# A change to a kernel

A Trainium2 kernel in Tile. Each change is traced through the code before it is run; then its result is given, and at the end why.

## The inputs

From the reference program:

~~~python
kernel_name = 'mk_gnn_preln_d2_gnn_r16_0e59d2'
~~~

The reference program's inputs, by name, type and shape:

~~~text
x: float32 [3125, 256]
src: int32 [103125]
dst: int32 [103125]
edge_type_8: int32 [103125]
L0_gnn_W0: float32 [8, 256, 256]
L0_gnn_b0: float32 [256]
L0_gnn_W1: float32 [8, 256, 256]
L0_gnn_b1: float32 [256]
L1_gnn_W_nb: float32 [256, 256]
L1_gnn_b_nb: float32 [256]
L1_gnn_W_self: float32 [256, 256]
L1_gnn_b_self: float32 [256]
~~~

## The kernel

This version passes the check below. Parts that the changes do not touch are left out, as marked.

~~~python
import math
from contextlib import ExitStack
import concourse.bass as bass
import concourse.tile as tile
from concourse import mybir
from concourse._compat import with_exitstack
F32 = mybir.dt.float32
FR = mybir.dt.float32r
BF = mybir.dt.bfloat16
I32 = mybir.dt.int32
I16 = mybir.dt.int16
U8 = mybir.dt.uint8
AF = mybir.ActivationFunctionType
OP = mybir.AluOpType
AX = mybir.AxisListType
PSUM = bass.MemoryType.PSUM
DRAM = bass.MemoryType.DRAM
N = 3125
D = 256
R = 8
E = 103125
NT = 25
NP = NT * 128
NJ = 806
EP = NJ * 128
EPS = 1e-5
GN = 6
GC = 2
CAP = GC * 128
AB = 3
OT = 21 * GN
NG = 174 * AB
GW = NT * GN
GM = 128
NDA = 3
NDB = 3
SN = 2
SC = 3
NS = NDB * 128 // SN
NK = NT * R
SW = NK * SN
SQ = 32
ABOVE = 40.0
BELOW = 75.0
SHIFT = 10.0
TINY = 1e-36
ROUND = 12582912.0
BIG = 3.0e38
BLOCKS = [4, 4, 4, 4, 4, 2, 3]
GB = 14
AHEAD = 6
LAG = 5
SPLIT_A = 0.35
SPLIT_B = 0.45
SPLIT_L = 0.0
LATE = 100
AF_AHEAD = 4
def _slack(q):
    return 5.0 * math.sqrt(1e5 * max(q * (1.0 - q), 0.0)) / 33.0 + 4.0
def _chunk_range(j):
    e0, e1 = 128 * j, 128 * j + 127
    lo = e0 / 33.0 - _slack(e0 / E)
    hi = e1 / 33.0 + _slack(min(e1 / E, 1.0))
    return max(int(math.floor(lo)), 0), min(int(math.ceil(hi)), N)
JSA, JSB = (next(j for j in range(NJ) if _chunk_range(j)[1] >= 128 * n) for n in (NDA, NDB))
def _windows():
    ws = []
    j = JSA
    while j < NJ:
        lo, hi = _chunk_range(j)
        t = lo // 128
        pure = hi <= 128 * t + 127
        base = 128 * t if pure else min(lo, NP - 128)
        k = j
        while k < NJ and not (k > j and k == JSB):
# ... lines 76 to 78 left out
            k += 1
        ws.append((base, _chunk_range(k - 1)[1], j, k))
        j = k
    return ws
WINDOWS = _windows()
def _start_range(node):
    c = 33.0 * node
    q = min(c / E, 1.0)
    s = 5.0 * math.sqrt(1e5 * q * (1.0 - q)) + 64.0
    return max(int((c - s) // 128), 0), min(int((c + s) // 128) + 1, NJ)
GROUPS = [(GN * g, EP - CAP) for g in range(NG)] + [(SN * g, EP - 128) for g in range(NS)]
def _batches():
    out = []
    for g0, n, per, stride, size in ((0, NG, 2, 3, 29), (NG, NS, 4, 2, 32)):
        for a in range(0, n // per, size):
            b = min(size, n // per - a)
            lo, hi = [], []
            for i in range(b):
                for u in range(per):
                    j0, j1 = _start_range(GROUPS[g0 + (a + i) * per + u][0])
                    lo.append(j0 - stride * i)
                    hi.append(j1 - stride * i)
            out.append((g0 + a * per, b, per, stride, min(lo), max(hi) - min(lo)))
    return out
BATCHES = _batches()
PADC = 16
BASE = [128.0 * (j0 + stride * i) for _, b, per, stride, j0, _ in BATCHES for i in range(b) for _ in range(per)]
@with_exitstack
def gnn_kernel(ctx: ExitStack, tc, x, src_c, dst_c, et_c, src_r, dst_r, et_r, base, W0, b0, W1, b1,
               WnT, bn, WsT, bs, out):
    nc = tc.nc
    cst = ctx.enter_context(tc.tile_pool(name="cst", bufs=1))
    dr = ctx.enter_context(tc.tile_pool(name="dr", bufs=1, space=DRAM))
    tab0 = dr.tile([N, R * D], F32, name="tab0")
    tab1 = dr.tile([N, R * D], F32, name="tab1")
    pairs = dr.tile([EP, 3], F32, name="pairs")
    adj = dr.tile([NT, 128, NT * OT], BF, name="adj")
    sel = dr.tile([128, NDB * 128 // SQ, NK * SQ], U8, name="sel")
    x1d = dr.tile([NP, D], F32, name="x1d")
    hd = dr.tile([NP, D], F32, name="hd")
    sd = dr.tile([NP, D], F32, name="sd")
    nbd = dr.tile([NP, D], F32, name="nbd")
    xwd = dr.tile([NP, 2 * D], F32, name="xwd")
    def bcast(ap, n):
        return bass.AP(tensor=ap.tensor, offset=ap.offset, ap=[[0, 128], [1, n]])
    iota = cst.tile([128, 128], F32, name="iota")
    shf = cst.tile([128, 384], F32, name="shf")
    ident = shf[:, 128:256]
    shift = cst.tile([128, 1], F32, name="shift")
    ones = cst.tile([128, 128], F32, name="ones")
    idx = cst.tile([128, NJ], I32, name="idx")
    dwf = cst.tile([128, NJ], F32, name="dwf")
    starts = cst.tile([1, len(GROUPS)], I32, name="starts")
    tests = cst.tile([128, 4], F32, name="tests")
    fi = cst.tile([1, 1], I32, name="fi")
    bt0 = cst.tile([128, 2, D], F32, name="bt0")
    bt1 = cst.tile([128, 2, D], F32, name="bt1")
    bsn = cst.tile([128, 2, D], F32, name="bsn")
    def split(pool, src, shape, tag):
        hi = pool.tile(shape, FR, name=tag + "h", tag=tag + "h")
        lo = pool.tile(shape, FR, name=tag + "l", tag=tag + "l")
        nc.scalar.copy(hi, src)
        nc.vector.tensor_tensor(lo, src, hi, op=OP.subtract)
        return hi, lo
    def split_slow(pool, src, shape, tag):
        hi = pool.tile(shape, FR, name=tag + "h", tag=tag + "h")
        lo = pool.tile(shape, FR, name=tag + "l", tag=tag + "l")
        nc.scalar.copy(hi, src)
        yield 0
        nc.vector.tensor_tensor(lo, src, hi, op=OP.subtract)
        return hi, lo
    def transposes(pt, h):
        for k in range(2):
            nc.tensor.transpose(pt[:, 128 * k:128 * k + 128], h[:, 128 * k:128 * k + 128], ident)
        return pt[:, 0:256].rearrange("p (k d) -> p k d", k=2)
    def products_in(ps, hT, W, c0, c1):
        th, tl = hT
        wh, wl = W
        for k in range(2):
            for i, (a, b) in enumerate(((th, wh), (th, wl), (tl, wh))):
                nc.tensor.matmul(ps, a[:, k, :], b[:, k, c0:c1], start=k == 0 and i == 0, stop=k == 1 and i == 2)
            yield 0.65
    def run(gen):
        for _ in gen:
            pass
    def stats(pool, xt, mv):
        st = pool.tile([128, 6], F32, name="st", tag="st")
        nc.vector.bn_stats(st, xt)
        nc.vector.bn_aggr(mv, st)
    def scales(pool, mv, n):
        va = pool.tile([128, n, 1], F32, name="va", tag=f"va{n}")
        nc.vector.tensor_scalar(va, mv[:, :, 1:2], EPS, None, op0=OP.add)
        rs = pool.tile([128, n, 1], F32, name="rs", tag=f"rs{n}")
# ... lines 172 to 174 left out
        er = pool.tile([128, n, 1], F32, name="er", tag=f"er{n}")
        nc.vector.tensor_tensor(er, rs, va, op=OP.mult)
        nc.vector.tensor_tensor(er, er, rs, op=OP.mult)
        nc.vector.tensor_scalar(er, er, -0.5, 1.5, op0=OP.mult, op1=OP.add)
        nc.vector.tensor_tensor(rs, rs, er, op=OP.mult)
        nm = pool.tile([128, n, 1], F32, name="nm", tag=f"nm{n}")
        nc.vector.scalar_tensor_tensor(nm, mv[:, :, 0:1], -1.0, rs, op0=OP.mult, op1=OP.mult)
        yield 0
        return rs, nm
    def layernorm_relu(pool, xt, h):
        mv = pool.tile([128, 1, 2], F32, name="mv", tag="mv")
        stats(pool, xt, mv[:, 0, :])
        yield 0
        rs, nm = yield from scales(pool, mv, 1)
        nc.scalar.activation(h, xt, AF.Relu, bias=nm[:, 0, :], scale=rs[:, 0, :])
        yield 0
    def weights(pool, raws, W, eng, parts):
        hi = pool.tile([128, 2, R * D], FR, name="Wh", tag="Wh")
        lo = pool.tile([128, 2, R * D], FR, name="Wl", tag="Wl")
        for r in range(R):
            c = slice(D * r, D * r + D)
            raw = []
            def load(raw=raw, r=r):
                raw.append(raws.tile([128, 2, D], F32, name="raww", tag="traw", bufs=3))
                eng.dma_start(raw[0], W[r].rearrange("(k i) o -> i k o", k=2))
            def part(raw=raw, c=c):
                nc.scalar.copy(hi[:, :, c], raw[0])
                nc.vector.tensor_tensor(lo[:, :, c], raw[0], hi[:, :, c], op=OP.subtract)
            parts.append((load, part))
        return hi, lo
    def weights_sn(pool, raws):
        hi = pool.tile([128, 2, 2 * D], FR, name="Sh", tag="Sh")
        lo = pool.tile([128, 2, 2 * D], FR, name="Sl", tag="Sl")
        for k in range(2):
            raw = raws.tile([128, 2, D], F32, name="rawsn", tag="traw", bufs=3)
            nc.sync.dma_start(raw[:, 0, :], WsT[128 * k:128 * k + 128, :])
            nc.sync.dma_start(raw[:, 1, :], WnT[128 * k:128 * k + 128, :])
            rw = raw.rearrange("p a o -> p (a o)")
            nc.scalar.copy(hi[:, k, :], rw)
            nc.vector.tensor_tensor(lo[:, k, :], rw, hi[:, k, :], op=OP.subtract)
        return hi, lo
    slots = []
    def acquire():
        while not slots:
            yield 0
        return slots.pop(0)
    def fresh(pool):
        def get():
            yield from ()
            return pool.tile([128, 512], F32, name="psT", tag="psT")
        return get
    gate = {"n": 0}
    def relation_rows(wk, get, put, hT, W, bt, tab, t, depth=3, eng=nc.scalar):
        p = min(128, N - 128 * t)
        done = None
        for q in range(R // 2):
# ... lines 231 to 235 left out
            pre = wk.tile([128, 512], F32, name="pre", tag="pre")
# ... lines 237 to 239 left out
            row = wk.tile([128, 512], F32, name="row", tag="row", bufs=depth)
# ... lines 241 to 248 left out
    per = main.enter_context(tc.tile_pool(name="per", bufs=1))
    bld = ExitStack()
    pb = bld.enter_context(tc.tile_pool(name="pb", bufs=1, side="right"))
    iotw = pb.tile([128, SW, SC], I16, name="iotw")
    iota2 = pb.tile([128, GW, AB * GC], I16, name="iota2")
    gbase = pb.tile([128, NG, 2], I16, name="gbase")
    sbase = pb.tile([128, NS, 2], F32, name="sbase")
    acnt = per.tile([128, NG // AB], F32, name="acnt")
    scnt = per.tile([128, NS], F32, name="scnt")
    nodeg = per.tile([128, NT], F32, name="nodeg")
    gbuf = [per.tile([128, D + 2], F32, name=f"g{i}") for i in range(GB)]
    def constants():
        for g in gbuf:
            nc.gpsimd.memset(g[:, D:D + 2], 1.0)
        nc.gpsimd.memset(shift, SHIFT)
        nc.gpsimd.iota(iotw, pattern=[[1, SW], [0, SC]], base=0, channel_multiplier=0)
        nc.gpsimd.iota(iota2, pattern=[[1, GW], [0, AB * GC]], base=0, channel_multiplier=0)
        nc.gpsimd.memset(gbase, 0.0)
        for g in range(0, NG, GM):
            nc.gpsimd.iota(gbase[:, g:min(g + GM, NG), 0], pattern=[[GW, min(GM, NG - g)]], base=0,
                           channel_multiplier=0)
        nc.gpsimd.memset(sbase, 0.0)
        nc.gpsimd.iota(sbase[:, :, 1], pattern=[[SW, NS]], base=0, channel_multiplier=0,
                       allow_small_or_imprecise_dtypes=True)
    with ExitStack() as es:
        w0 = es.enter_context(tc.tile_pool(name="w0", bufs=1))
        xk = es.enter_context(tc.tile_pool(name="xk", bufs=4))
        wk = es.enter_context(tc.tile_pool(name="wk0", bufs=3))
        sm = es.enter_context(tc.tile_pool(name="sm0", bufs=4))
        pp = es.enter_context(tc.tile_pool(name="prep", bufs=1))
        p_tp = es.enter_context(tc.tile_pool(name="p_tp0", bufs=2, space=PSUM))
        p_T = es.enter_context(tc.tile_pool(name="p_T0", bufs=5, space=PSUM))
        p_f = es.enter_context(tc.tile_pool(name="p_f", bufs=1, space=PSUM))
        dif = pp.tile([128, 384], F32, name="dif")
        nc.gpsimd.iota(dif, pattern=[[1, 384]], base=-128, channel_multiplier=-1,
                       allow_small_or_imprecise_dtypes=True)
        nc.vector.tensor_scalar(shf, dif, 0.0, None, op0=OP.is_equal)
        nc.gpsimd.memset(ones, 1.0)
        nc.gpsimd.iota(iota, pattern=[[1, 128]], base=0, channel_multiplier=0,
                       allow_small_or_imprecise_dtypes=True)
        XG = 4
        xts = {}
        mvs = {}
        coef = {}
        group = {t: (g, min(g + XG, NT)) if t else (0, 1) for g in range(1, NT, XG) for t in range(g, g + XG)}
        group[0] = (0, 1)
        def load_x(t0):
            t1 = group[t0][1]
            xg = xk.tile([128, XG, D], F32, name="xg", tag="xg")
            nc.sync.dma_start(xg[:, :t1 - t0, :], x[128 * t0:128 * t1, :].rearrange("(t p) d -> p t d", p=128))
            for t in range(t0, t1):
                xts[t] = xg[:, t - t0, :]
# ... lines 301 to 310 left out
        def measure(t):
            if t < NT:
                t0, t1 = group[t]
                if t == t0:
                    mvs[t0] = sm.tile([128, t1 - t0, 2], F32, name="mv", tag=f"mv{t1 - t0}")
                    if t > 0 and t1 < NT:
                        load_x(t1)
                stats(sm, xts[t], mvs[t0][:, t - t0, :])
                yield
                if t == t1 - 1:
                    coef[t0] = yield from scales(sm, mvs.pop(t0), t1 - t0)
        def normalize(t):
            if t < NT:
                t0 = group[t][0]
                rs, nm = coef[t0]
                hs[t] = wk.tile([128, D], F32, name="h", tag="h")
                nc.scalar.activation(hs[t], xts.pop(t), AF.Relu, bias=nm[:, t - t0, :], scale=rs[:, t - t0, :])
        def transpose_h(t):
            return transposes(p_tp.tile([128, 512], F32, name="pt", tag="tp"), hs.pop(t))
        ints = {}
        for nm in ("d", "s", "e", "dr", "sr", "er"):
            ints[nm] = pp.tile([128, NJ], I32, name="i" + nm)
        stb = pp.tile([1, len(GROUPS)], F32, name="stb")
        dcp = pp.tile([128, PADC + NJ + PADC], I16, name="dcp")
        dcf = pp.tile([128, NJ], F32, name="dcf")
        scr = pp.tile([128, NJ], F32, name="scr")
        nodes = pp.tile([128, len(GROUPS)], I16, name="nodes")
        cnt = pp.tile([128, len(GROUPS)], F32, name="cnt")
        pr = pp.tile([128, NJ, 3], F32, name="pr")
        t1 = pp.tile([128, NJ], F32, name="t1")
        t2 = pp.tile([128, NJ], F32, name="t2")
        t3 = pp.tile([128, NJ], F32, name="t3")
        t4 = pp.tile([128, NJ], F32, name="t4")
        fs = {nm: pp.tile([128, NJ], F32, name="f" + nm) for nm in ("dr", "sr", "er")}
        def load_edges():
            for nm, srcd in (("d", dst_c), ("s", src_c), ("e", et_c), ("dr", dst_r), ("sr", src_r), ("er", et_r)):
                nc.sync.dma_start(ints[nm], srcd)
            nc.sync.dma_start(stb, base)
            for bt, lb in ((bt1, (b1, b1)), (bsn, (bs, bn))):
                for k in range(2):
                    nc.sync.dma_start(bt[:, k, :], bcast(lb[k], D))
        def quotient(q, v, n):
            nc.gpsimd.tensor_scalar(q, v, 1.0 / n, (n - 1) / (2.0 * n), op0=OP.mult, op1=OP.subtract)
            nc.gpsimd.tensor_scalar(q, q, ROUND, ROUND, op0=OP.add, op1=OP.subtract)
        def affine(o, v, m, w):
            nc.gpsimd.tensor_scalar(t4, v, float(m), None, op0=OP.mult)
            nc.gpsimd.tensor_tensor(o, t4, w, op=OP.add)
        def keys():
            for nm in ("dr", "sr", "er"):
                nc.gpsimd.tensor_copy(fs[nm], ints[nm])
            quotient(t1, fs["sr"], 128)
            quotient(t2, fs["dr"], GN)
            quotient(t3, t2, GM)
            affine(pr[:, :, 1], t1, -128, fs["sr"])
            affine(t2, t2, GW - GN, fs["dr"])
            affine(t2, t3, -GW * GM, t2)
            affine(pr[:, :, 0], t1, GN, t2)
            quotient(t2, fs["dr"], SN)
            affine(t2, t2, SW - SN, fs["dr"])
            affine(t3, t1, R, fs["er"])
            affine(pr[:, :, 2], t3, SN, t2)
            nc.gpsimd.dma_start(pairs.rearrange("(p j) k -> p (j k)", p=128), pr.rearrange("p j k -> p (j k)"))
        def prepare():
            nc.vector.tensor_copy(dcp[:, PADC:PADC + NJ], ints["d"])
            yield
            nc.vector.tensor_copy(dcf, ints["d"])
            yield
            nc.vector.scalar_tensor_tensor(idx, ints["s"], 8.0, ints["e"], op0=OP.mult, op1=OP.add)
            yield
            for i, (lo, hi, j0, j1) in enumerate(WINDOWS):
                nc.vector.tensor_scalar(dwf[:, j0:j1], dcf[:, j0:j1], float(lo), None, op0=OP.subtract)
                if i % 6 == 5:
                    yield
            yield
            mm = pp.tile([128, 4], F32, name="mm")
            nc.vector.tensor_reduce(mm[:, 0:1], dwf[:, JSA:], AX.X, OP.max)
            yield
            nc.vector.tensor_reduce(mm[:, 1:2], dwf[:, JSA:], AX.X, OP.min)
            nc.vector.tensor_scalar(mm[:, 1:2], mm[:, 1:2], -1.0, 127.0, op0=OP.mult, op1=OP.add)
            yield
            for k, (j, n) in enumerate(((JSA, NDA), (JSB, NDB))):
                nc.vector.tensor_reduce(mm[:, 2 + k:3 + k], dcf[:, :j], AX.X, OP.max)
                nc.vector.tensor_scalar(mm[:, 2 + k:3 + k], mm[:, 2 + k:3 + k], 128.0 * (n - 1), None, op0=OP.subtract)
            nc.vector.tensor_reduce(tests[:, 0:1], mm, AX.X, OP.max)
            yield
            nc.vector.tensor_scalar(scr, dcf, 128.0 * NDB, None, op0=OP.is_lt, op1=OP.add, accum_out=tests[:, 1:2])
            yield
            for g, b, per, stride, j0, w in BATCHES:
                cmp = pp.tile([128, 1792], BF, name="cmp", tag="cmp", bufs=2)
                cv = cmp[:, :b * per * w].rearrange("p (b u w) -> p b u w", b=b, u=per)
                win = dcp[:, PADC + j0:PADC + j0 + 1]
                win = bass.AP(tensor=win.tensor, offset=win.offset, ap=[win.ap[0], [stride, b], [0, per], [1, w]])
                nv = nodes[:, g:g + b * per].rearrange("p (b u) -> p b u", b=b)
                nc.vector.tensor_tensor(cv, win, nv[:, :, :, None].to_broadcast([128, b, per, w]), op=OP.is_lt)
                yield
                nc.vector.tensor_reduce(cnt[:, g:g + b * per], cv.rearrange("p b u w -> p (b u) w"), AX.X, OP.add)
                yield
            for g0, g1 in ((0, 300), (300, NG), (NG, NG + NS)):
                pc = p_f.tile([1, 512], F32, name="pc", tag="pf")
                nc.tensor.matmul(pc[:, :g1 - g0], ones[:, 0:1], cnt[:, g0:g1], start=True, stop=True)
                yield
                nc.vector.tensor_tensor(stb[:, g0:g1], stb[:, g0:g1], pc[:, :g1 - g0], op=OP.add)
                nc.vector.tensor_scalar(starts[:, g0:g1], stb[:, g0:g1], float(GROUPS[g0][1]), 0.0,
                                        op0=OP.min, op1=OP.max)
                yield
        prep = prepare()
# ... lines 417 to 425 left out
        for t in range(NT):
# ... lines 427 to 429 left out
            for q in range(R // 2):
# ... lines 431 to 447 left out
                if t == 0 and q == 3:
                    load_edges()
                    constants()
                    nc.gpsimd.memset(dcp[:, :PADC], -1.0)
                    nc.gpsimd.memset(dcp[:, PADC + NJ:], 32767.0)
                    for g0, g1, step in ((0, NG, GN), (NG, NG + NS, SN)):
                        nc.gpsimd.iota(nodes[:, g0:g1], pattern=[[step, g1 - g0]], base=0, channel_multiplier=0)
                    keys()
                if t >= 2 and q % 2 == 1:
                    next(prep, None)
            run(norm)
            run(rows)
        run(prep)
    lay = main.enter_context(ExitStack())
    op_ = lay.enter_context(tc.tile_pool(name="oh", bufs=AHEAD + 4))
    wv = lay.enter_context(tc.tile_pool(name="wv", bufs=2))
    wk = lay.enter_context(tc.tile_pool(name="wk", bufs=2))
    sm = lay.enter_context(tc.tile_pool(name="sm", bufs=4))
    gs = lay.enter_context(tc.tile_pool(name="gs", bufs=3))
    ps_ = main.enter_context(tc.tile_pool(name="ps", bufs=1, space=PSUM))
    bank = [ps_.tile([128, 512], F32, name=f"bank{i}") for i in range(6)]
    dbank = [ps_.tile([128, 512], F32, name=f"dbank{i}") for i in range(2)]
    SUMS = bank[2:4]
    urgent = []
    later = []
    clock = {"credit": 0.0}
    def advance(queue):
        for g in list(queue):
            try:
                clock["credit"] -= next(g)
            except StopIteration:
                queue.remove(g)
    def drain(queue):
        while queue:
            tick()
    def tick():
        clock["credit"] = min(clock["credit"] + 1.0, 1.2)
        advance(urgent)
        while later and clock["credit"] > 0:
            head = later[:1]
            advance(head)
            if not head:
                later.pop(0)
    def aggregate(tab, wid, nd, js, frac, wsum, begin, done, after):
        tv = tab.rearrange("n (r o) -> (n r) o", o=D)
        wins = [w for w in WINDOWS if w[2] >= js]
        spans = [[t for t in range(nd, NT) if lo <= min(128 * t + 127, N) and hi >= 128 * t] for lo, hi, _, _ in wins]
        writes = {t: sum(t in s for s in spans) for t in range(nd, NT)}
        left = dict(writes)
# ... lines 497 to 504 left out
        def gather(j):
            if j < NJ:
                nc.gpsimd.indirect_dma_start(
                    out=gbuf[j % GB][:, 0:D], out_offset=None, in_=tv,
                    in_offset=bass.IndirectOffsetOnAxis(ap=idx[:, j:j + 1], axis=0))
        def one_hot(j):
            if j < NJ:
                hot[j] = op_.tile([128, 128], FR, name="oh", tag="oh")
                nc.vector.tensor_scalar(hot[j], iota, dwf[:, j:j + 1], None, op0=OP.is_equal)
        def upper(j):
            if j < NJ and cut[j]:
                gh = gs.tile([128, D + 2], FR, name="gh", tag="gh")
                nc.scalar.copy(gh[:, :wid], gbuf[j % GB][:, :wid])
                halves[j] = [gh]
        def lower(j):
            if j < NJ and cut[j]:
                gl = gs.tile([128, D], FR, name="gl", tag="gl")
                nc.vector.tensor_tensor(gl, gbuf[j % GB][:, 0:D], halves[j][0][:, 0:D], op=OP.subtract)
                halves[j].append(gl)
        copied = set()
        busy = {}
        open_ = set()
        def enter(t):
            while busy.get(t % 2, t) != t:
                yield 0
            if t % 2 not in busy:
                busy[t % 2] = t
                begin(t)
        def leave(t):
            left[t] -= 1
            if not left[t]:
                urgent.append(done(t, SUMS[t % 2], lambda t=t: busy.pop(t % 2)))
        fresh_ = set(range(nd, NT))
        def first_of(t):
            new = t in fresh_
            fresh_.discard(t)
            return new
        def window(w, pw):
# ... lines 543 to 546 left out
            wt = wv.tile([128, D + 2], F32, name="wt", tag="wt")
# ... lines 548 to 566 left out
        turn = []
        for w, (lo, hi, j0, j1) in enumerate(wins):
            pure = spans[w] == [lo // 128] and lo % 128 == 0
            if pure:
# ... lines 571 to 574 left out
            else:
                pw = wsum[len(turn) % 2]
                while len(turn) >= 2 and turn[-2] not in copied:
                    tick()
                turn.append(w)
            for j in range(j0, j1):
                gather(j + LAG)
                upper(j + 3)
                lower(j + 2)
                one_hot(j + AHEAD)
                oh = hot.pop(j)
                new = j == j0 if not pure else first_of(t)
                end = j == j1 - 1 and not (pure and left[t] > 1)
                if j in halves:
                    gh, gl = halves.pop(j)
# ... lines 590 to 599 left out
            else:
                urgent.append(window(w, pw))
        drain(urgent)
    def ramp(points):
        def due(j):
            for (a, x), (b, y) in zip(points, points[1:]):
                if j < b:
                    return x + (y - x) * max(j + 1 - a, 0) / (b - a)
            return points[-1][1]
        return due
    def paced(gen, due, n, state):
        while state[0] < n * due and state[0] <= n:
            state[0] += 1
            c = next(gen, None)
            if c is None:
                state[0] = n + 1
            else:
                clock["credit"] -= c
    def dense(dn, tab, nd, done):
# ... lines 619 to 624 left out
        def load(i):
            if i < len(units):
                u, q = units[i]
                p = min(128, N - 128 * u)
                if q == 0:
                    sraw[u] = dn.tile([128, nq, R, SQ], U8, name="sraw", tag="sraw")
                    nc.sync.dma_start(sraw[u].rearrange("p a k d -> p a (k d)"),
                                      sel[:, :nq, R * SQ * u:R * SQ * (u + 1)])
                raw[i] = dn.tile([128, 2, D], F32, name="traw", tag="traw", bufs=3)
                nc.sync.dma_start(raw[i][:p].rearrange("p k o -> p (k o)"),
                                  tab[128 * u:128 * u + p, 512 * q:512 * q + 512])
        def stage(i, step):
            if i >= len(units):
                return
            u, q = units[i]
            p = min(128, N - 128 * u)
            if step == 0:
                th = dn.tile([128, 2, D], FR, name="dth", tag="dth")
                nc.scalar.copy(th[:p], raw[i][:p])
                fr[i] = [th]
            elif step == 1:
                sf = dn.tile([128, 2, n], FR, name="dsf", tag="dsf")
# ... lines 647 to 649 left out
            elif step == 2:
                tl = dn.tile([128, 2, D], FR, name="dtl", tag="dtl")
                nc.vector.tensor_tensor(tl[:p], raw.pop(i)[:p], fr[i][0][:p], op=OP.subtract)
                fr[i].append(tl)
            else:
                load(i + 3)
# ... lines 656 to 674 left out
    DPIECES = 6 + 4 * (NT * R // 2) + 1
    with ExitStack() as es:
        rw = es.enter_context(tc.tile_pool(name="rw", bufs=2))
        w1 = es.enter_context(tc.tile_pool(name="w1", bufs=1))
        dn = es.enter_context(tc.tile_pool(name="dn", bufs=2))
        ag = es.enter_context(tc.tile_pool(name="ag", bufs=2))
        ab = es.enter_context(tc.tile_pool(name="ab", bufs=2))
# ... lines 682 to 687 left out
        def fetch(kind, n):
            size, c, g0, top = (SC, 1, NG, NS) if kind == "s" else (AB, GC, 0, NG)
            while ahead[kind] < min(n, top):
                g = ahead[kind]
                m = min(size, top - g)
                ahead[kind] += m
                pg = ag.tile([128, size, c, 3], F32, name="pg" + kind, tag="pg" + kind, bufs=5)
                fetched[kind, g // size] = pg
                _, sts = nc.values_load_multi_w_load_instructions(
                    starts[0:1, g0 + g:g0 + g + m], engines=[mybir.EngineType.SP], min_val=0,
                    max_val=GROUPS[g0 + g][1], skip_runtime_bounds_check_because="clamped on chip to this range")
                for i, st in enumerate(sts):
                    nc.sync.dma_start(pg[:, i].rearrange("p c k -> p (c k)"),
                                      pairs[bass.ds(st, 128 * c), :].rearrange("(p c) k -> p (c k)", c=c))
        def selection():
            hot = {}
            prep_ = {}
            def one_hots(b, step):
                if SC * b >= NS:
                    return
                n = min(SC, NS - SC * b)
                g = SC * b
                if step == 0:
                    fetch("s", g + 4 * SC)
                    pg = fetched.pop(("s", b))
                    vf = ag.tile([128, SC, 2], F32, name="vf", tag="vf")
                    nc.vector.tensor_tensor(vf[:, :n], pg[:, :n, 0, 1:3], sbase[:, g:g + n], op=OP.subtract)
                    vi = ag.tile([128, 2, SC], I16, name="vi", tag="vi")
                    nc.vector.tensor_scalar(vi[:, :, :n], vf[:, :n].rearrange("p g k -> p k g"), -1.0, float(SW),
                                            op0=OP.max, op1=OP.min)
                    ol = ag.tile([128, 128, SC], BF, name="ols", tag="ols")
                    nc.vector.tensor_tensor(ol[:, :, :n], iotw[:, 0:128, :n],
                                            vi[:, None, 0, :n].to_broadcast([128, 128, n]), op=OP.is_equal)
                    prep_[b] = (ol, vi)
                else:
                    ol, vi = prep_.pop(b)
                    ov = ag.tile([128, SW, SC], BF, name="ovs", tag="ovs")
# ... lines 725 to 737 left out
            for g in range(NS + 3):
# ... lines 739 to 742 left out
                if 0 < g <= NS:
                    q, r = divmod(g - 1, SQ // SN)
                    if r == 0:
                        sq = ab.tile([128, NK, SQ], U8, name="sq", tag="sq")
# ... lines 747 to 760 left out
        SPIECES = NS + 7
        def adjacency():
# ... lines 763 to 769 left out
            def one_hots(b, step):
                if b >= last:
                    return
                if step == 0:
                    fetch("a", AB * (b + 4))
                    pg = fetched.pop(("a", b))
                    vi = ag.tile([128, 2, AB, GC], I16, name="via", tag="via")
                    nc.vector.tensor_tensor(vi.rearrange("p k a c -> p a c k"), pg[:, :, :, 0:2],
                                            gbase[:, AB * b:AB * b + AB, None, :].to_broadcast([128, AB, GC, 2]),
                                            op=OP.subtract)
                    vi = vi.rearrange("p k a c -> p k (a c)")
                    ol = ag.tile([128, 128, AB * GC], BF, name="ola", tag="ola")
# ... lines 782 to 784 left out
                else:
                    ol, vi = prep_.pop(b)
                    ov = ag.tile([128, GW, AB * GC], BF, name="ova", tag="ova")
# ... lines 788 to 796 left out
            for b in range(last + 1):
# ... lines 798 to 801 left out
                if b > 0:
                    t, r = divmod(b - 1, per_t)
                    if r == 0:
                        at = ab.tile([128, NT, OT], BF, name="at", tag="at")
                        if t == NT - 1:
                            for u in range(NT):
                                nc.gpsimd.memset(at[:, u, GN * AB * (last - b + 1):], 0.0)
                    w = GN * AB
                    nc.scalar.activation(at[:, :, w * r:w * r + w].rearrange("p u (i d) -> p i u d", i=AB),
                                         ps.rearrange("p (i u d) -> p i u d", i=AB, d=GN),
                                         AF.Copy, accum_out=acnt[:, b - 1:b])
                    if r == per_t - 1 or b == last:
                        if t < nrow:
                            yield 0
                            pn = bank[5]
                            for u in range(0, NT, 4):
                                m = min(4, NT - u)
                                nc.tensor.matmul(pn[0:2, :m * OT], onesr, at[:, u:u + m, :].rearrange("p u d -> p (u d)"),
                                                 start=u == 0, stop=u + m == NT)
                            yield 1.5
                            nc.vector.tensor_reduce(drow[:, OT * t:OT * t + OT],
                                                    pn[0:1, :4 * OT].rearrange("p (u d) -> p d u", u=4), AX.X, OP.add)
                        store = [(t, h, at) for h in range(5)]
                one_hots(b + 1, 0)
# ... lines 826 to 843 left out
        APIECES = 2 * NG // AB + 2 * nrow + 16
        drow = per.tile([1, nrow * OT], F32, name="drow")
        onesr = per.tile([128, 2], BF, name="onesr")
        nc.vector.tensor_copy(onesr, ones[:, 0:2])
        def after_a(t, pc, free):
# ... lines 849 to 851 left out
            h1 = wk.tile([128, D], F32, name="h", tag="h")
# ... lines 853 to 860 left out
            hT = yield from split_slow(wk, pt, [128, 2, 128], "hT")
            slots.append(slot)
            yield 0
            yield from relation_rows(rw, acquire, slots.append, hT, W1s, bt1, tab1, t)
            gate["n"] -= 1
        def dense_rows(pd):
            hi = rw.tile([128, 2, NDA * 128], FR, name="dh", tag="dh", bufs=1)
            lo = rw.tile([128, 2, NDA * 128], FR, name="dl", tag="dl", bufs=1)
            for c in range(2):
                nc.scalar.copy(hi[:, c, :], pd[c])
            def gen():
                yield 0
                for c in range(2):
                    nc.vector.tensor_tensor(lo[:, c, :], pd[c], hi[:, c, :], op=OP.subtract)
                slots.append(dbank[0])
                yield 0
                for t in range(NDA):
                    c = slice(128 * t, 128 * t + 128)
                    yield from relation_rows(rw, acquire, slots.append, (hi[:, :, c], lo[:, :, c]), W1s, bt1, tab1, t)
            urgent.append(gen())
        slots.append(bank[4])
        gens = {"s": selection(), "a": adjacency(), "d": dense(dn, tab0, NDA, dense_rows)}
        cnts = {"s": [0], "a": [0], "d": [0]}
        jd = JSA + 150
        pace_s = ramp([(JSA, 0.0), (jd - 4, 1.0)])
        pace_d = ramp([(jd, 0.0), (NJ - 60, 1.0)])
        pace_a = ramp([(jd - 10, 0.0), (NJ - 20, 1.0)])
        def frac_a(j):
            return 0.0 if j < jd else SPLIT_A if j < NJ - LATE else SPLIT_L
        def after_chunk_a(j):
            if parts and j >= JSA + 4 and (j - JSA) % 3 == 0:
                parts.pop(0)[1]()
                if len(parts) >= 3:
                    parts[2][0]()
            if j < jd:
                paced(gens["s"], pace_s(j), SPIECES, cnts["s"])
            else:
                paced(gens["d"], pace_d(j), DPIECES, cnts["d"])
            paced(gens["a"], pace_a(j), APIECES, cnts["a"])
        aggregate(tab0, D + 2, NDA, JSA, frac_a, bank[0:2], lambda t: None, after_a,
                  after_chunk_a)
        for k in "sad":
            run(gens[k])
    bld.close()
    big = main.enter_context(tc.tile_pool(name="big", bufs=1))
    tbl = main.enter_context(tc.tile_pool(name="tbl", bufs=2))
    ek = main.enter_context(tc.tile_pool(name="ek", bufs=2))
    aq = main.enter_context(tc.tile_pool(name="aq", bufs=4))
    slots[:] = [bank[4]]
    wsum = [bank[0][:, 0:D], bank[0][:, D:]]
    JOBS = [bank[1], bank[5]]
    dns = ExitStack()
    dn = dns.enter_context(tc.tile_pool(name="dnb", bufs=2))
    Wsn = weights_sn(big, dn)
    acc = big.tile([128, NT, 512], F32, name="acc")
    M0 = big.tile([128, D], F32, name="M0")
    bsm = big.tile([128, D], F32, name="bsm")
    smax = big.tile([128, D], F32, name="smax")
    smin = big.tile([128, D], F32, name="smin")
    first = [sum(BLOCKS[:i]) for i in range(len(BLOCKS))]
    block_of = [i for i, n in enumerate(BLOCKS) for _ in range(n)]
    final = len(BLOCKS) - 1
    tabs = {}
# ... lines 924 to 927 left out
    def runs(us):
        out_ = []
        for i, u in enumerate(us):
            if out_ and out_[-1][0] + out_[-1][2] == u:
                out_[-1][2] += 1
            else:
                out_.append([u, i, 1])
        return out_
    def partial(b, av, po, fresh):
        th, tl = tabs[b]
        n = BLOCKS[b]
        for u in range(n):
            nc.tensor.matmul(po[:OT], av[:, u, :], th[:, u, :], start=fresh and u == 0, stop=False)
            nc.tensor.matmul(po[:OT], av[:, u, :], tl[:, u, :], start=False, stop=u == n - 1)
            yield 0.43
    def jobs(b):
        loaded = {}
        def load(t):
            if t < NT:
                a = aq.tile([128, max(BLOCKS), OT], BF, name="a", tag="a")
                loaded[t] = a
                for u, i, n in runs(members[b]):
                    nc.sync.dma_start(a[:, i:i + n, :].rearrange("p a b -> p (a b)"),
                                      adj[t, :, OT * u:OT * (u + n)])
        def convert(t):
            if t < NT:
                a = aq.tile([128, max(BLOCKS), OT], FR, name="ar", tag="ar", bufs=3)
                nc.scalar.copy(a[:, :BLOCKS[b], :], loaded[t][:, :BLOCKS[b], :])
                loaded[t] = a
# ... lines 957 to 975 left out
    def begin_b(t):
        xin[t] = wk.tile([128, D], F32, name="xt", tag="xt", bufs=4)
        nc.sync.dma_start(xin[t], x[128 * t:128 * t + 128, :])
    def after_b(t, get, free=None):
# ... lines 980 to 982 left out
        rows = slice(128 * t, 128 * t + 128)
        p = min(128, N - 128 * t)
        x1 = wk.tile([128, D], F32, name="x1", tag="x1")
        if callable(get):
# ... lines 987 to 989 left out
            nc.vector.tensor_tensor(x1, pc, xin.pop(t), op=OP.add)
            slots.append(slot)
        else:
            nc.vector.tensor_tensor(x1, get[:, 0:D], xin.pop(t), op=OP.add)
            free()
        h = wk.tile([128, D], F32, name="h", tag="h")
# ... lines 996 to 1001 left out
        xw = wk.tile([128, 2, D], F32, name="xw", tag="xw")
        nc.vector.scalar_tensor_tensor(xw[:, 0, :], h, nodeg[:, t:t + 1], x1, op0=OP.mult, op1=OP.add)
        yield 0.22
        hT = yield from split_slow(wk, pt, [128, 2, 128], "hT")
        slots.append(slot)
        yield 0
        slot = yield from acquire()
# ... lines 1009 to 1014 left out
        if i == 0:
            while prog["jobs"] < b - 1:
                yield 0
            tabs[b] = [tbl.tile([128, max(BLOCKS), 512], FR, name=n, tag=n) for n in ("th", "tl")]
        while b not in tabs:
            yield 0
        members[b].append(t)
        th, tl = tabs[b]
        sn = wk.tile([128, 2, D], F32, name="sn", tag="sn")
        s, nb = sn[:, 0, :], sn[:, 1, :]
        ex = ek.tile([128, 512], F32, name="ex", tag="ex")
        if pos == 0:
            nc.vector.tensor_tensor(s, ps[:, 0:D], bsn[:, 0, :], op=OP.add)
            pm = transposes(bank[5], s)
            mcol = ek.tile([128, 2], F32, name="mcol", tag="mcol")
            nc.vector.tensor_reduce(mcol, pm, AX.X, OP.max)
            for k in range(2):
                nc.vector.tensor_scalar(ex[:, 128 * k:128 * k + 128], ident, mcol[:, k:k + 1], None, op0=OP.mult)
            pM = bank[1][:, 0:D]
            nc.tensor.matmul(pM, ones, ex[:, 0:D], start=True, stop=True)
            nc.scalar.copy(M0, pM)
            nc.vector.tensor_tensor(bsm, bsn[:, 0, :], M0, op=OP.subtract)
        nc.vector.tensor_tensor(ex[:, 0:D], ps[:, 0:D], bsm, op=OP.add)
        nc.vector.tensor_scalar(ex[:, 0:D], ex[:, 0:D], ABOVE, None, op0=OP.min)
        nc.vector.tensor_tensor(sn, ps.rearrange("p (k o) -> p k o", k=2), bsn, op=OP.add)
        slots.append(slot)
        yield 0
        nc.scalar.activation(ex[:, 0:D], ex[:, 0:D], AF.Exp, bias=shift)
        yield 0
        nc.vector.tensor_tensor(ex[:, D:], ex[:, 0:D], h, op=OP.mult)
        nc.scalar.copy(th[:, i, 0:D], ex[:, 0:D])
        yield 0
        nc.scalar.copy(th[:, i, D:], ex[:, D:])
        nc.vector.tensor_tensor(tl[:, i, 0:D], ex[:, 0:D], th[:, i, 0:D], op=OP.subtract)
        yield 0
        nc.vector.tensor_tensor(tl[:, i, D:], ex[:, D:], th[:, i, D:], op=OP.subtract)
        ready[b] += 1
        if ready[b] == BLOCKS[b] and b < final:
            later.append(jobs(b))
        yield 0
        wf = wk.tile([128, 2, D], F32, name="wf", tag="wf", bufs=1)
        nc.vector.tensor_tensor(wf[:, 0, :], nb, M0, op=OP.add)
        nc.vector.tensor_tensor(wf[:, 1, :], nb, M0, op=OP.add)
        nc.vector.tensor_tensor(wf[:, 0, :], wf[:, 0, :], wf[:, 1, :], op=OP.subtract)
        yield 0
        nc.scalar.activation(xw[:, 1, :], wf[:, 0, :], AF.Exp)
# ... lines 1061 to 1063 left out
        else:
            nc.vector.tensor_tensor(smax[:p], smax[:p], s[:p], op=OP.max)
            nc.vector.tensor_tensor(smin[:p], smin[:p], s[:p], op=OP.min)
        yield 0
        nc.sync.dma_start(xwd[rows, :], xw.rearrange("p k o -> p (k o)"))
        gate["n"] -= 1
    def dense_b(pd):
        dsb = dn.tile([128, 2, 128 * NDB], F32, name="dsb", tag="dsf")
        for c in range(2):
            nc.scalar.copy(dsb[:, c, :], pd[c])
        slots.append(dbank[0])
        JOBS.append(dbank[1])
        def get(t, slot):
            for c in range(2):
                nc.tensor.transpose(slot[:, 128 * c:128 * c + 128], dsb[:, c, 128 * t:128 * t + 128], ident)
            return slot[:, 0:D]
        def gen():
            for t in range(NDB):
                begin_b(t)
                yield 0
                yield 0
                yield from after_b(t, lambda slot: get(t, slot))
        urgent.append(gen())
    gd = dense(dn, tab1, NDB, dense_b)
    cd = [0]
# ... lines 1089 to 1093 left out
    def load_final(t):
        if t < NT:
            a = tq.tile([128, nf, OT], BF, name="af", tag="af", bufs=AF_AHEAD)
            for u, i, m in frun:
                nc.sync.dma_start(a[:, i:i + m].rearrange("p a b -> p (a b)"), adj[t, :, OT * u:OT * (u + m)])
            xw = tq.tile([128, 2, D], F32, name="xws", tag="xws", bufs=AF_AHEAD + 2)
            nc.sync.dma_start(xw[:OT].rearrange("p k o -> p (k o)"), xwd[OT * t:OT * t + OT, :])
            loads[t] = (a, xw)
    def convert_final(t):
        if t < NT:
            a = tq.tile([128, nf, OT], FR, name="afr", tag="afr", bufs=3)
            nc.scalar.copy(a, loads[t][0])
            loads[t] = (a, loads[t][1])
    def after_chunk_b(j):
        nonlocal tq
        paced(gd, pace_b(j), DPIECES, cd)
        if j == NJ - 20:
            dns.close()
            tq = main.enter_context(tc.tile_pool(name="tq", bufs=4))
            for t in range(AF_AHEAD):
                load_final(t)
    aggregate(tab1, D, NDB, JSB, lambda j: SPLIT_B, wsum, begin_b, after_b, after_chunk_b)
    def verdict():
        v = ek.tile([128, 2, D], F32, name="v2", tag="ex")
        nc.vector.scalar_tensor_tensor(v[:, 0, :], smax, ABOVE, M0, op0=OP.subtract, op1=OP.subtract)
        yield 0
        nc.vector.scalar_tensor_tensor(v[:, 1, :], M0, BELOW, smin, op0=OP.subtract, op1=OP.subtract)
        yield 0
        nc.vector.tensor_reduce(tests[:, 2:3], v, AX.XY, OP.max)
        yield 0
        tot = ek.tile([128, 2], F32, name="tot", tag="tot")
# ... lines 1125 to 1136 left out
        f = ek.tile([1, 4], F32, name="f", tag="f")
# ... lines 1138 to 1150 left out
    def finish_tile(t, num, den, xz):
        p = min(OT, N - OT * t)
        nc.gpsimd.tensor_tensor(num[:OT], num[:OT], den[:OT], op=OP.mult)
        nc.gpsimd.tensor_tensor(num[:OT], num[:OT], xz[:OT], op=OP.add)
        nc.sync.dma_start(out[OT * t:OT * t + p, :], num[:p])
# ... lines 1156 to 1159 left out
    for t in range(NT):
# ... lines 1161 to 1167 left out
        num = tq.tile([128, D], F32, name="num", tag="num", bufs=4)
        nc.scalar.copy(num[:OT], po[:OT, D:])
        den = tq.tile([128, D], F32, name="den", tag="den", bufs=4)
# ... lines 1171 to 1183 left out
    with tc.If(fv < 1):
        with ExitStack() as es:
            gl = es.enter_context(tc.tile_pool(name="gl", bufs=2))
            ga = es.enter_context(tc.tile_pool(name="ga", bufs=1))
            sm = es.enter_context(tc.tile_pool(name="smg", bufs=4))
            p_g = es.enter_context(tc.tile_pool(name="p_g", bufs=2, space=PSUM))
            p_T = es.enter_context(tc.tile_pool(name="p_Tg", bufs=2, space=PSUM))
            tbank = lambda: p_T.tile([128, 512], F32, name="psT", tag="psT")
# ... lines 1192 to 1197 left out
            dci = ga.tile([128, NJ], I32, name="dci")
            nc.sync.dma_start(dci, dst_c)
            dcf = ga.tile([128, NJ], F32, name="dcfg")
            nc.vector.tensor_copy(dcf, dci)
            def aggregate_any(tab):
                tv = tab.rearrange("n (r o) -> (n r) o", o=D)
                acc = ga.tile([128, NT, D], F32, name="accg", tag="accg")
                nc.vector.memset(acc, 0.0)
                with tc.For_i(0, NJ, 1) as j:
                    ix = gl.tile([128, 1], I32, name="ix", tag="ix")
                    nc.vector.tensor_copy(ix, idx[:, bass.ds(j, 1)])
                    dd = gl.tile([128, 1], F32, name="dd", tag="dd")
                    nc.vector.tensor_copy(dd, dcf[:, bass.ds(j, 1)])
                    g = gl.tile([128, D], F32, name="gg", tag="gg")
# ... lines 1212 to 1214 left out
                    for t in range(NT):
                        dt_ = gl.tile([128, 1], F32, name="dt_", tag="dt_")
                        nc.vector.tensor_scalar(dt_, dd, float(128 * t), None, op0=OP.subtract)
                        oh = gl.tile([128, 128], F32, name="ohg", tag="ohg")
                        nc.vector.tensor_scalar(oh, iota, dt_, None, op0=OP.is_equal)
                        ps = p_g.tile([128, D], F32, name="psg", tag="psg")
# ... lines 1221 to 1228 left out
            for t in range(NT):
                rows = slice(128 * t, 128 * t + 128)
                xt = gl.tile([128, D], F32, name="xt", tag="xt")
# ... lines 1232 to 1234 left out
                h = gl.tile([128, D], F32, name="h", tag="h")
# ... lines 1236 to 1240 left out
                sn = gl.tile([128, 2, D], F32, name="sn", tag="sn")
# ... lines 1242 to 1244 left out
        with ExitStack() as es:
            g1 = es.enter_context(tc.tile_pool(name="g1", bufs=1))
            g2 = es.enter_context(tc.tile_pool(name="g2", bufs=2))
            p_g = es.enter_context(tc.tile_pool(name="p_g1", bufs=4, space=PSUM))
            iots = g1.tile([128, NP], F32, name="iots")
            nc.gpsimd.iota(iots, pattern=[[1, NP]], base=0, channel_multiplier=0,
                           allow_small_or_imprecise_dtypes=True)
            scf = g1.tile([128, NJ], F32, name="scf")
            dgf = g1.tile([128, NJ], F32, name="dgf")
            for dst_f, src_d in ((scf, src_c), (dgf, dst_c)):
                raw = g1.tile([128, NJ], I32, name="rawi", tag="rawi")
                nc.sync.dma_start(raw, src_d)
                nc.vector.tensor_copy(dst_f, raw)
            A = g1.tile([128, NP], F32, name="A")
            nb = g1.tile([128, D], F32, name="nbg")
            mx = g1.tile([128, D], F32, name="mxg")
            den = g1.tile([128, D], F32, name="deng")
            num = g1.tile([128, D], F32, name="numg")
            RB = 25
            def rows(src_d, r, tag):
                v = g1.tile([128, RB, D], F32, name=tag, tag=tag)
                nc.sync.dma_start(v.rearrange("p r d -> p (r d)"),
                                  src_d.rearrange("(b r) d -> b (r d)", r=RB)[bass.ds(r, 1), :].to_broadcast([128, RB * D]))
                return v
            def counts(r):
                c = g2.tile([128, RB], F32, name="cb", tag="cb")
                nc.vector.tensor_copy(c, A[:, bass.ds(r * RB, RB)])
                return c
            for t in range(NT):
                nc.vector.memset(A, 0.0)
                with tc.For_i(0, NJ, 1) as j:
                    sc = g2.tile([128, 1], F32, name="sc", tag="sc")
                    nc.vector.tensor_copy(sc, scf[:, bass.ds(j, 1)])
                    dc = g2.tile([128, 1], F32, name="dc", tag="dc")
                    nc.vector.tensor_scalar(dc, dgf[:, bass.ds(j, 1)], float(128 * t), None, op0=OP.subtract)
                    od = g2.tile([128, 128], BF, name="od", tag="od")
                    nc.vector.tensor_scalar(od, iota, dc, None, op0=OP.is_equal)
                    os_ = g1.tile([128, NP], BF, name="os_", tag="os_")
                    nc.vector.tensor_scalar(os_, iots, sc, None, op0=OP.is_equal)
                    for c0 in range(0, NP, 512):
                        c1 = min(c0 + 512, NP)
                        ps = p_g.tile([128, 512], F32, name="psn", tag="psn")
# ... lines 1287 to 1292 left out
                with tc.For_i(0, N // RB, 1) as r:
# ... lines 1294 to 1299 left out
                    red = g2.tile([128, D], F32, name="red", tag="red")
# ... lines 1301 to 1304 left out
                with tc.For_i(0, N // RB, 1) as r:
# ... lines 1306 to 1313 left out
                    red = g2.tile([128, D], F32, name="red", tag="red")
# ... lines 1315 to 1319 left out
                x1 = g1.tile([128, D], F32, name="x1g", tag="x1g")
                nc.sync.dma_start(x1, x1d[128 * t:128 * t + 128, :])
                hh = g1.tile([128, D], F32, name="hhg", tag="hhg")
# ... lines 1323 to 1331 left out
_ORDER = ["x", "src_c", "dst_c", "et_c", "src_r", "dst_r", "et_r", "base", "W0", "b0", "W1", "b1", "WnT", "bn", "WsT", "bs"]
def layout(x, src, dst, edge_type_8, L0_gnn_W0, L0_gnn_b0, L0_gnn_W1, L0_gnn_b1,
           L1_gnn_W_nb, L1_gnn_b_nb, L1_gnn_W_self, L1_gnn_b_self):
    import numpy as np
    def pad(v, fill):
        r = np.full((EP,), fill, dtype=v.dtype)
        r[:E] = v
        return r
# ... lines 1340 to 1345 left out
    T = lambda v: np.ascontiguousarray(np.asarray(v).T)
# ... lines 1347 to 1352 left out
def kernel(**inputs):
# ... lines 1354 to 1358 left out
    args = [nc.dram_tensor(f"in_{k}_dram", arrays[f"in_{k}_dram"].shape,
                           mybir.dt.from_np(arrays[f"in_{k}_dram"].dtype), kind="ExternalInput").ap()
            for k in _ORDER]
    args.append(nc.dram_tensor("out_0_dram", (N, D), F32, kind="ExternalOutput").ap())
# ... lines 1363 to 1367 left out
~~~

## The check

Each version is built for the chip and then run in the instruction-level simulator with its race detector on. The run must end, and the outputs must be finite and agree with the reference within bounds. A version can fail by a data race, a semaphore race, a deadlock, NaN or inf, wrong values, a read of memory that it has not written, or a refusal by the build. The simulator fills memory that was never written with NaN and refuses most reads of bytes that still belong to an earlier tile. Tile gives a tile its slot at its first write; tiles of one tag take their slots in the order in which the code first writes them, while other ready work may be reordered; a deadlock over slots is found when the kernel is built.

## Change 1, to the kernel above

~~~diff
--- before.py
+++ after.py
@@ -130,6 +130,7 @@
     dwf = cst.tile([128, NJ], F32, name="dwf")
     starts = cst.tile([1, len(GROUPS)], I32, name="starts")
     tests = cst.tile([128, 4], F32, name="tests")
+    mm = cst.tile([128, 4], F32, name="mm")
     fi = cst.tile([1, 1], I32, name="fi")
     bt0 = cst.tile([128, 2, D], F32, name="bt0")
     bt1 = cst.tile([128, 2, D], F32, name="bt1")
@@ -370,6 +371,9 @@
             affine(t3, t1, R, fs["er"])
             affine(pr[:, :, 2], t3, SN, t2)
             nc.gpsimd.dma_start(pairs.rearrange("(p j) k -> p (j k)", p=128), pr.rearrange("p j k -> p (j k)"))
+        def offsets():
+            for lo, hi, j0, j1 in WINDOWS:
+                nc.gpsimd.tensor_scalar(dwf[:, j0:j1], dcf[:, j0:j1], float(lo), None, op0=OP.subtract)
         def prepare():
             nc.vector.tensor_copy(dcp[:, PADC:PADC + NJ], ints["d"])
             yield
@@ -377,21 +381,9 @@
             yield
             nc.vector.scalar_tensor_tensor(idx, ints["s"], 8.0, ints["e"], op0=OP.mult, op1=OP.add)
             yield
-            for i, (lo, hi, j0, j1) in enumerate(WINDOWS):
-                nc.vector.tensor_scalar(dwf[:, j0:j1], dcf[:, j0:j1], float(lo), None, op0=OP.subtract)
-                if i % 6 == 5:
-                    yield
-            yield
-            mm = pp.tile([128, 4], F32, name="mm")
-            nc.vector.tensor_reduce(mm[:, 0:1], dwf[:, JSA:], AX.X, OP.max)
-            yield
-            nc.vector.tensor_reduce(mm[:, 1:2], dwf[:, JSA:], AX.X, OP.min)
-            nc.vector.tensor_scalar(mm[:, 1:2], mm[:, 1:2], -1.0, 127.0, op0=OP.mult, op1=OP.add)
-            yield
             for k, (j, n) in enumerate(((JSA, NDA), (JSB, NDB))):
                 nc.vector.tensor_reduce(mm[:, 2 + k:3 + k], dcf[:, :j], AX.X, OP.max)
                 nc.vector.tensor_scalar(mm[:, 2 + k:3 + k], mm[:, 2 + k:3 + k], 128.0 * (n - 1), None, op0=OP.subtract)
-            nc.vector.tensor_reduce(tests[:, 0:1], mm, AX.X, OP.max)
             yield
             nc.vector.tensor_scalar(scr, dcf, 128.0 * NDB, None, op0=OP.is_lt, op1=OP.add, accum_out=tests[:, 1:2])
             yield
@@ -455,6 +447,8 @@
                     keys()
                 if t >= 2 and q % 2 == 1:
                     next(prep, None)
+            if t == 8:
+                offsets()
             run(norm)
             run(rows)
         run(prep)
@@ -885,9 +879,18 @@
         pace_s = ramp([(JSA, 0.0), (jd - 4, 1.0)])
         pace_d = ramp([(jd, 0.0), (NJ - 60, 1.0)])
         pace_a = ramp([(jd - 10, 0.0), (NJ - 20, 1.0)])
+        def spread():
+            nc.vector.tensor_reduce(mm[:, 0:1], dwf[:, JSA:], AX.X, OP.max)
+            yield 0
+            nc.vector.tensor_reduce(mm[:, 1:2], dwf[:, JSA:], AX.X, OP.min)
+            yield 0
+            nc.vector.tensor_scalar(mm[:, 1:2], mm[:, 1:2], -1.0, 127.0, op0=OP.mult, op1=OP.add)
+            nc.vector.tensor_reduce(tests[:, 0:1], mm, AX.X, OP.max)
         def frac_a(j):
             return 0.0 if j < jd else SPLIT_A if j < NJ - LATE else SPLIT_L
         def after_chunk_a(j):
+            if j == JSA + 20:
+                urgent.append(spread())
             if parts and j >= JSA + 4 and (j - JSA) % 3 == 0:
                 parts.pop(0)[1]()
                 if len(parts) >= 3:
~~~

### Trace

1. Hunks in order.
 - cst gains `mm`, [128, 4] F32, 16 bytes of data per partition; the pp tile of the same name goes away.
 - A new `offsets()` issues the `dwf[:, j0:j1]` subtractions through `nc.gpsimd` instead of `nc.vector`; operands are dwf (cst) and dcf (pp).
 - `prepare()` loses the dwf loop with its yields, the reductions into mm columns 0 and 1, and the reduction into `tests[:, 0:1]`. Columns 2 and 3 stay.
 - The tile loop calls `offsets()` at t == 8, after the q loop.
 - `spread()` is a new generator on VectorE writing mm columns 0 and 1 and `tests[:, 0:1]`; `after_chunk_a` appends it to `urgent` at j == JSA + 20.
 - No PSUM bank, pool tag or manual semaphore changes.

2. Is dcf written before `offsets()` reads it, in code order? `nc.vector.tensor_copy(dcf, ints["d"])` is the second piece of `prepare()`. The loop advances it by `if t >= 2 and q % 2 == 1: next(prep, None)`, with q from 0 to 3, so there are two pieces per tile. At t = 2, q = 1 writes dcp and q = 3 writes dcf. When t = 8 ends, 7 tiles have given 14 pieces. The dcf write therefore precedes the reads in the trace, and the dependency tracker sees a VectorE write followed by GpSimd reads. `ints["d"]` comes from `load_edges()` at t = 0, q = 3. No read of unwritten bytes arises here.

3. Is the operation legal on GpSimd? Operands are fp32 SBUF slices with one immediate, `op0=OP.subtract`, second scalar None. `affine` issues the one-operator form with None on GpSimd, and `quotient` uses subtract there. The Trainium skill's bar on GpSimd concerns PSUM; dwf and dcf come from `cst` and `pp`, which have no PSUM space. Slices such as `dwf[:, j0:j1]` start at partition 0 and at 4-byte multiples. Values are integers of a few thousand minus an integer base, so the fp32 differences are exact and equal the former VectorE results.

4. Does the loop write everything of dwf that is read? `_windows` is partly left out, but `j = JSA` at the start, `j = k` after each append and `while j < NJ` make the ranges contiguous from JSA to 806. The first range starts at JSA, and the last ends at or beyond the last chunk under the same expressions that the removed loop used. Readers are `dwf[:, j:j + 1]` in `one_hot` and `dwf[:, JSA:]` in `spread()`. `aggregate` takes `w[2] >= js`, with js either JSA or JSB, so columns below JSA are not asked for in the printed path. Coverage is unchanged.

5. Can a dwf reader now come before `offsets()`? In the printed code `prepare()` no longer reads dwf; its remaining pieces use dcf, dcp, nodes, cnt and stb. `one_hot` sits in `aggregate`, called after the whole `with ExitStack() as es:` block. t == 8 is reached since NT is 25. Lines 417 to 447 are partly left out and are not guessed at.

6. Does the release of pp endanger the GpSimd reads of dcf? The release of a tile depends on all its accessors, including these new ones, so a later tile over the bytes waits for them. The later rebinding `dcf = ga.tile(...)` happens after the call has issued its instructions, so the closure resolves to the pp tile when called.

7. Can the shift make a cycle? GpSimd at t = 8 waits for a VectorE copy from t = 2. VectorE's batch pieces wait for the GpSimd memsets and `nodes` iota of t = 0, which stand earlier on the GpSimd queue. Indirect gathers follow in the trace. Each wait points to an earlier trace entry. Neither new routine takes a slot in a rotating tag; `mm` is a single cst tile. No cycle is formed.

8. Removing the pieces makes the batch pieces come sooner. With the first three pieces done at t = 2 and 3, the mm columns 2 and 3 piece is next, at t = 3, q = 3; scr follows at t = 4, and the batches after it. Are their inputs ready in trace order? `nodes`, the dcp pads and stb are all issued at t = 0, q = 3, and dcp's middle at t = 2. `cmp` rotates with two buffers, each written then reduced. `pc` uses tag "pf" with one buffer, each use written by a matmul with `start=True` and read before the next. The pieces remain in their own order, and `run(prep)` drains the rest. Fine.

9. Who writes mm before `tensor_reduce(tests[:, 0:1], mm, ...)`? Columns 2 and 3 are written by `prepare()`, which is exhausted in the preparation block. Column 0 is written by `spread()`'s first piece, column 1 by its second, and it is remapped with -1.0 and 127.0 in the third. The reduction comes last, so all four columns are written. The VectorE read-after-write between the last two instructions is a real hazard by the Trainium skill, which says its drain gives no visibility; in this kernel that edge is between overlapping tile regions, which the dependency tracker orders with semaphores. Nothing is inside a critical section.

10. Does `spread()` run at all? For JSA, `_chunk_range(j)[1] >= 384`: with 18 or so of slack, e1/33 must reach about 365, so j is near 94, and JSA + 20 is near 114, well under 806. The call site of the `after` callback is in the left-out part of `aggregate`; `after_chunk_a` relies on individual j values for its `% 3` pacing. Once appended, `advance(urgent)` iterates a copy of the list, so an append between ticks is safe. Pieces yield 0, a number that `clock["credit"] -= next(g)` accepts. First trip reduces column 0, second column 1, third finishes and StopIteration removes it. `drain(urgent)` at the end of `aggregate` finishes any rest.

11. Is `tests[:, 0:1]` read too early? The consumers are in `verdict`, defined after the second `aggregate`; its middle is left out, but `tests[:, 2:3]` is written there first. `spread()` finishes in the first `aggregate`. Column 1 keeps its accumulator write. The verdict value is the same maximum over the same four numbers, so the branch `tc.If(fv < 1)` keeps its condition.

12. Does `mm` in the outer scope collide? `prepare()` and `spread()` only store through slices and never rebind it, so both close over the cst tile. Printed lines rebind no `mm` in the function body. The footprint growth is a small tile, with its predecessor in pp gone.

13. Weighing: the riskiest new access is GpSimd reading dcf, closed by the `tensor_copy(dcf, ints["d"])` piece at t = 2; next is the delayed `tests[:, 0:1]`, closed by `drain(urgent)`. No printed line yields a fault, so the forecast is a pass.

Verdict before the run: it passes the check (chance of passing: 92 in 100).

### Result

The version passed the check.

## Why change 1 passed

A near version read memory that it had not written, or went out of bounds:

~~~text
RuntimeError: Attempt to read data for sbuf tensor dcf_164 (id: 56) accessed memory that's uninitialized
~~~

From that version to this one:

~~~diff
--- before.py
+++ after.py
@@ -372,4 +372,5 @@
             affine(pr[:, :, 2], t3, SN, t2)
             nc.gpsimd.dma_start(pairs.rearrange("(p j) k -> p (j k)", p=128), pr.rearrange("p j k -> p (j k)"))
+        def offsets():
             for lo, hi, j0, j1 in WINDOWS:
                 nc.gpsimd.tensor_scalar(dwf[:, j0:j1], dcf[:, j0:j1], float(lo), None, op0=OP.subtract)
@@ -447,4 +448,6 @@
                 if t >= 2 and q % 2 == 1:
                     next(prep, None)
+            if t == 8:
+                offsets()
             run(norm)
             run(rows)
~~~

The likeliest break was the new GpSimd read of `dcf` in `offsets()`. `dcf` is first written by the second piece of `prepare()`, `nc.vector.tensor_copy(dcf, ints["d"])`. Until `run(prep)` after the tile loop, the printed code advances it only under `if t >= 2 and q % 2 == 1`, so that write is traced at t = 2, q = 3. The call stands under `if t == 8:`, six tiles later in program order, so the read is recorded against an existing write and is ordered after it.

The near version had no `def offsets():`; the same loop stood at the end of `keys()`, which is called at t = 0, q = 3. Its reads of `dcf` were therefore traced before any write. Tile takes dependencies from program order, so the later copy could not serve them, and the run stopped with `sbuf tensor dcf_164 ... uninitialized`. The message names the tensor; that the reader is the moved loop follows from the two differing places, the only ones that change. The rule comes from the code and the message: the writer must come first in trace order.

The deferred maximum is also sound: `mm` columns 2 and 3 are written in `prepare()`, columns 0 and 1 in `spread()` before its reduction, and `spread()` ends inside the first `aggregate`, at `drain(urgent)` at the latest.

On a chip. No chip run of this version is shown, and a pass in the simulator leaves that open.

The trace in hindsight. Step 2 decided it: write at t = 2, q = 3, read at t = 8, and 7 tiles give 14 pieces as stated. Step 4's "ends at or beyond the last chunk" is looser than the code: `k` grows only while `k < NJ`, so the last window ends at exactly 806. Step 10's "18 or so of slack" is low, and its "near 94" and "near 114" are each one high: for chunk 93 the slack is about 19.4 and the upper bound 384, so JSA is 93 and the append comes at j = 113. Neither alters the conclusion. Step 10 rested on the left-out call site in `aggregate`, step 11 on the left-out part of `verdict`; the pass is consistent with both assumptions.

To carry over. When work moves from a generator that is advanced piecewise into a direct call, find the loop trip at which the generator writes each operand and check that the call is traced after it.
